# # Adapter-plus-LoRA kernel: third sample split at half its contraction between plain fp32 and hi/lo fp32r, with the start-up schedule of ACT, DVE and PE reordered

A Trainium2 kernel in raw Bass, reviewed for correctness before it was run.

## The reference

~~~python
import numpy as np
import jax
import jax.numpy as jnp
def _softmax(x, axis=-1):
    return jax.nn.softmax(x, axis=axis)
def _gelu(x):
    return jax.nn.gelu(x, approximate=True)
def _silu(x):
    return jax.nn.silu(x)
def _sigmoid(x):
    return jax.nn.sigmoid(x)
def _layernorm(x, axis=-1, eps=1e-05):
    m = jnp.mean(x, axis=axis, keepdims=True)
    v = jnp.var(x, axis=axis, keepdims=True)
    return (x - m) / jnp.sqrt(v + eps)
def _scatter_add(tgt, idx, src, axis=0):
    return tgt.at[idx].add(src)
def _segment_sum(src, seg, n):
    return jax.ops.segment_sum(src, seg, n)
kernel_name = 'mk_adaln_ffn_d1_seqx_r8_a91e5d'
def setup_inputs(seed: int=0):
    np.random.seed(seed)
    _w = jnp.asarray
    def _rec_inputs():
        import jax
        import jax.numpy as jnp
        _rk = jax.random.key(seed)
        x = -7.109e-05 + 0.9999 * jax.random.normal(jax.random.fold_in(_rk, 1), (8, 128, 512), jnp.float32)
        _lenS = 128 - jax.random.randint(jax.random.fold_in(_rk, 7), (8,), 0, max(1, 128 // 4) + 1, jnp.int32)
        _lenS2 = 128 - jax.random.randint(jax.random.fold_in(_rk, 8), (8,), 0, max(1, 128 // 4) + 1, jnp.int32)
        itok_B_1_14 = jax.random.randint(jax.random.fold_in(_rk, 11), (8,), 1, 15, jnp.int32)
        return (x, itok_B_1_14)
    x, itok_B_1_14 = _rec_inputs()
    def _L0_cond_setup():
        import jax, jax.numpy as jnp
        import numpy as np
        B, S, D_IN = (8, 256, 512)
        A, D_OUT = (16, 512)
        key = jax.random.key(seed)
        k1, k2, k3 = jax.random.split(key, 3)
        x = jax.random.normal(k1, (B, S, D_IN), dtype=jnp.float32)
        weight = jax.random.normal(k2, (A, D_OUT, D_IN), dtype=jnp.float32) * 0.02
        adapter_ids = jax.random.randint(k3, (B,), 0, A, dtype=jnp.int64)
        return {'x': x, 'weight': weight, 'adapter_ids': adapter_ids}
    _L0_cond_all = _L0_cond_setup()
    _L0_cond_in = {k: v for k, v in _L0_cond_all.items() if k in ('weight',)}
    del _L0_cond_all
    def _L0_ffn_setup():
        import jax, jax.numpy as jnp
        import numpy as np
        IMAGE_START_POS = 34
        Q_START = IMAGE_START_POS + 72 + 1
        Q_END = -1
        LORA_ALPHA = 32
        LORA_RANK = 16
        SCALING = LORA_ALPHA / LORA_RANK
        key = jax.random.key(seed)
        ks = jax.random.split(key, 7)
        B_, S, D, O, E, R = (4, 256, 512, 512, 8, LORA_RANK)
        s = 0.02
        return {'x': jax.random.normal(ks[0], (B_, S, D), jnp.float32), 'W': jax.random.normal(ks[1], (O, D), jnp.float32) * s, 'b': jax.random.normal(ks[2], (O,), jnp.float32) * s, 'A': jax.random.normal(ks[3], (E, R, D), jnp.float32) * s, 'B': jax.random.normal(ks[4], (E, O, R), jnp.float32) * s, 'router_W': jax.random.normal(ks[5], (E, D), jnp.float32) * s, 'router_b': jax.random.normal(ks[6], (E,), jnp.float32) * s}
    _L0_ffn_all = _L0_ffn_setup()
    _L0_ffn_in = {k: v for k, v in _L0_ffn_all.items() if k in ('W', 'b', 'A', 'B', 'router_W', 'router_b')}
    del _L0_ffn_all
    return {'x': x, 'itok_B_1_14': itok_B_1_14, 'L0_cond_weight': _L0_cond_in['weight'], 'L0_ffn_W': _L0_ffn_in['W'], 'L0_ffn_b': _L0_ffn_in['b'], 'L0_ffn_A': _L0_ffn_in['A'], 'L0_ffn_B': _L0_ffn_in['B'], 'L0_ffn_router_W': _L0_ffn_in['router_W'], 'L0_ffn_router_b': _L0_ffn_in['router_b']}
def reference(x, itok_B_1_14, L0_cond_weight, L0_ffn_W, L0_ffn_b, L0_ffn_A, L0_ffn_B, L0_ffn_router_W, L0_ffn_router_b):
    import jax
    import jax.numpy as jnp
    def _L0_cond_ref(x, weight, adapter_ids):
        import jax, jax.numpy as jnp
        import numpy as np
        B, S, D_IN = (8, 256, 512)
        A, D_OUT = (16, 512)
        w = weight[adapter_ids]
        return jnp.einsum('bij,bkj->bik', x, w)
    def _L0_ffn_ref(x, W, b, A, B, router_W, router_b):
        import jax, jax.numpy as jnp
        import numpy as np
        IMAGE_START_POS = 34
        Q_START = IMAGE_START_POS + 72 + 1
        Q_END = -1
        LORA_ALPHA = 32
        LORA_RANK = 16
        SCALING = LORA_ALPHA / LORA_RANK
        x_q = x[:, Q_START:Q_END, :]
        q = x_q.mean(axis=1)
        logits = q @ router_W.T + router_b
        routing = jax.nn.softmax(logits, axis=-1)
        base = x @ W.T + b
        t = jnp.einsum('bsd,erd->bser', x, A)
        lora = jnp.einsum('bser,eor,be->bso', t, B, routing) * SCALING
        return base + lora
    x = x + _L0_ffn_ref(_L0_cond_ref(x, L0_cond_weight, itok_B_1_14), L0_ffn_W, L0_ffn_b, L0_ffn_A, L0_ffn_B, L0_ffn_router_W, L0_ffn_router_b)
    return x
_drawn_inputs = setup_inputs
def setup_inputs(seed=0):
    import zlib
    import numpy as np
    out = dict(_drawn_inputs(seed))
    spreads = {}
    factors = {'L0_ffn_b': 2.909,
     'L0_ffn_A': 4.662,
     'L0_ffn_B': 4.658,
     'L0_ffn_router_W': 8.0,
     'L0_ffn_router_b': 8.0}
    for name, (base, spread) in spreads.items():
        noise = np.random.default_rng([zlib.crc32(name.encode()), seed]).standard_normal(out[name].shape)
        drawn = base * np.exp(spread * noise) if base else spread * noise
        out[name] = jnp.asarray(drawn.astype(out[name].dtype))
    for name, factor in factors.items():
        out[name] = (out[name] * factor).astype(out[name].dtype)
    return out
~~~

## The kernel before

This version passed the check below.

~~~python
from contextlib import ExitStack
import concourse.bass as bass
from concourse import mybir
P = 128
F32 = mybir.dt.float32
F32R = mybir.dt.float32r
BF16 = mybir.dt.bfloat16
ALU = mybir.AluOpType
ACT = mybir.ActivationFunctionType
AX = mybir.AxisListType
Q_START, Q_END = 107, 127
LORA_SCALE = 2.0
CONSTS = 44
def adapter_lora_kernel(nc, xT, ids, wcT, azT, bT, consts, out):
    B, _, C, S = xT.shape
    D = C * P
    NADAPT = wcT.shape[0]
    E = (CONSTS - C) // (C + 1)
    R = P // E
    PAIRS = B // 2
    N2 = 2 * S
    RAW = 3
    WARM_UPS = 9
    assert S == P and C == 4 and B == 8
    with ExitStack() as ctx:
        def sb(name, shape, dt=F32):
            return ctx.enter_context(nc.sbuf_tensor(name, shape, dt))
        def psum(name):
            return ctx.enter_context(nc.psum_tensor(name, [P, D], F32))
        def sem(name):
            return ctx.enter_context(nc.semaphore(name))
        xT_raw = sb("xT_raw", [P, B, C, S])
        wc_raw = sb("wc_raw", [P, B, C, D])
        az_raw = sb("az_raw", [P, C + 1, C, P])
        b_raw = sb("b_raw", [P, D])
        const = sb("const", [P, CONSTS])
        xT_hi = [sb(f"xT_hi{n}", [P, C, S], F32R) for n in range(2)]
        xT_lo = [sb(f"xT_lo{n}", [P, C, S], F32R) for n in range(2)]
        wc_hi = [sb(f"wc_hi{n}", [P, C, D], F32R) for n in range(2)]
        wc_lo = [sb(f"wc_lo{n}", [P, C, D], F32R) for n in range(2)]
        az_hi = sb("az_hi", [P, C + 1, C, P], F32R)
        az_lo = sb("az_lo", [P, C + 1, C, P], F32R)
        b_hi = sb("b_hi", [P, D], F32R)
        b_lo = sb("b_lo", [P, D], F32R)
        ident = sb("ident", [P, P])
        ones = sb("ones", [P, P])
        mask = sb("mask", [P, E])
        warm = sb("warm", [P, D], BF16)
        junk = sb("junk", [P, 1])
        y_sb = sb("y_sb", [P, D])
        yT_hi = [sb(f"yT_hi{n}", [P, C, 2, S], F32R) for n in range(2)]
        yT_lo = [sb(f"yT_lo{n}", [P, C, 2, S], F32R) for n in range(2)]
        q = sb("q", [P, 2, C])
        prod = sb("prod", [P, 2, C, E])
        part = sb("part", [P, 2, E])
        logit = sb("logit", [P, 2, E])
        nmax = sb("nmax", [P, 2])
        expd = sb("expd", [P, 2, E])
        esum = sb("esum", [P, 2])
        rsum = sb("rsum", [P, 2])
        picked = sb("picked", [P, 2, E])
        rout = sb("rout", [P, 2])
        tsT_hi = sb("tsT_hi", [P, 2, S], F32R)
        tsT_lo = sb("tsT_lo", [P, 2, S], F32R)
        o_sb = sb("o_sb", [P, PAIRS, C, 2, S])
        ps_y = psum("ps_y")
        ps_yT = psum("ps_yT")
        ps_t = psum("ps_t")
        ps_l = psum("ps_l")
        ps_o = [psum(f"ps_o{c}") for c in range(C)]
        rw = const[:, 0:C * E]
        rbias = const[:, C * E:C * E + E]
        bias = const[:, C * E + E:CONSTS]
        x_in = [sem(f"x{b}_in") for b in range(B)]
        CHUNKS = [C if b < RAW else 2 for b in range(B)]
        wc_in = [[sem(f"wc{b}_in{n}") for n in range(CHUNKS[b])] for b in range(B)]
        az_in = [sem(f"az{n}_in") for n in range(C + 1)]
        b_in = sem("b_in")
        const_in = sem("const_in")
        stored = [sem(f"stored{g}") for g in range(PAIRS - 1)]
        last_stored = [sem(f"last_stored{c}") for c in range(C)]
        warm_ready = sem("warm_ready")
        ident_zeroed = sem("ident_zeroed")
        ident_ready = sem("ident_ready")
        mask_set = sem("mask_set")
        mask_ready = sem("mask_ready")
        ones_ready = sem("ones_ready")
        az_hi_ready = sem("az_hi_ready")
        az_lo_ready = sem("az_lo_ready")
        b_hi_ready = sem("b_hi_ready")
        b_lo_ready = sem("b_lo_ready")
        xT_hi_ready = sem("xT_hi_ready")
        xT_lo_ready = sem("xT_lo_ready")
        wc_hi_ready = sem("wc_hi_ready")
        wc_lo_ready = sem("wc_lo_ready")
        y_done = sem("y_done")
        y_copied = sem("y_copied")
        yT_done = sem("yT_done")
        yT_hi_ready = sem("yT_hi_ready")
        yT_lo_ready = sem("yT_lo_ready")
        q_ready = sem("q_ready")
        prod_ready = sem("prod_ready")
        part_ready = sem("part_ready")
        logit_done = sem("logit_done")
        logit_ready = sem("logit_ready")
        nmax_ready = sem("nmax_ready")
        exp_ready = sem("exp_ready")
        rsum_ready = sem("rsum_ready")
        rout_ready = sem("rout_ready")
        t_done = sem("t_done")
        tsT_hi_ready = sem("tsT_hi_ready")
        tsT_lo_ready = sem("tsT_lo_ready")
        o_done = [sem(f"o_done{c}") for c in range(C)]
        o_ready = [sem(f"o_ready{c}") for c in range(C)]
        HALF = C // 2
        def flat(t):
            return t.rearrange("p c s -> p (c s)")
        def per_chunk(t):
            return t.rearrange("p (c s) -> p c s", c=C)
        def chunks_of(b, n):
            per = C // CHUNKS[b]
            return slice(per * n, per * (n + 1))
        def halves_split(b, h):
            return 2 * (b - RAW) + h + 1
        block = ctx.enter_context(nc.Block())
        @block.sync
        def _(sp):
            _, a = nc.values_load_multi_w_load_instructions(ids, engines=[mybir.EngineType.SP], min_val=0,
                                                            max_val=NADAPT - 1)
            def load_wc(b):
                for n in range(CHUNKS[b]):
                    sp.dma_start(wc_raw[:, b, chunks_of(b, n), :].rearrange("p c o -> p (c o)"),
                                 wcT[bass.ds(a[b], 1), :, chunks_of(b, n), :].rearrange("a p c o -> (a p) (c o)"))\
                        .then_inc(wc_in[b][n], 16)
            def load_x(b):
                sp.dma_start(xT_raw[:, b], xT[b]).then_inc(x_in[b], 16)
            load_wc(0)
            load_wc(1)
            load_x(2)
            load_wc(2)
            for n in range(2, C + 1):
                sp.dma_start(az_raw[:, n], azT[n]).then_inc(az_in[n], 16)
            sp.dma_start(b_raw[:], bT).then_inc(b_in, 16)
            for b in range(RAW, B):
                load_x(b)
                load_wc(b)
            for g in range(PAIRS - 1):
                for c in range(C):
                    sp.wait_ge(o_ready[c], g + 1)
                sp.dma_start(out[g], o_sb[:, g].rearrange("p c b s -> p c (b s)")).then_inc(stored[g], 16)
            for c in range(C):
                sp.wait_ge(o_ready[c], PAIRS)
                sp.dma_start(out[PAIRS - 1, :, c], o_sb[:, PAIRS - 1, c].rearrange("p b s -> p (b s)"))\
                    .then_inc(last_stored[c], 16)
            for g in range(PAIRS - 1):
                sp.wait_ge(stored[g], 16)
            for c in range(C):
                sp.wait_ge(last_stored[c], 16)
        @block.gpsimd
        def _(pool):
            nc.gpsimd.memset(ident[:], 0.0).then_inc(ident_zeroed, 1)
            nc.gpsimd.memset(mask[:], LORA_SCALE).then_inc(mask_set, 1)
            nc.gpsimd.memset(ones[:], 1.0).then_inc(ones_ready, 1)
            pool.wait_ge(ident_zeroed, 1)
            nc.gpsimd.affine_select(out=ident[:], in_=ident[:], compare_op=ALU.not_equal, fill=1.0, base=0,
                                    pattern=[[-1, P]], channel_multiplier=1).then_inc(ident_ready, 1)
            pool.wait_ge(mask_set, 1)
            nc.gpsimd.affine_select(out=mask[:], in_=mask[:], compare_op=ALU.is_ge, fill=0.0, base=0,
                                    pattern=[[-R, E]], channel_multiplier=1).then_inc(mask_set, 1)
            pool.wait_ge(mask_set, 2)
            nc.gpsimd.affine_select(out=mask[:], in_=mask[:], compare_op=ALU.is_ge, fill=0.0, base=R - 1,
                                    pattern=[[R, E]], channel_multiplier=-1).then_inc(mask_ready, 1)
        @block.scalar
        def _(act):
            copy = nc.scalar.copy
            def hi_az(n):
                act.wait_ge(az_in[n], 16)
                copy(flat(az_hi[:, n]), flat(az_raw[:, n])).then_inc(az_hi_ready, 1)
            def hi_b():
                act.wait_ge(b_in, 16)
                copy(b_hi[:], b_raw[:]).then_inc(b_hi_ready, 1)
            def copy_y(b, bank):
                act.wait_ge(y_done, b + 1)
                copy(y_sb[:], bank[:]).then_inc(y_copied, 1)
            def hi_yT(b):
                act.wait_ge(yT_done, b + 1)
                copy(yT_hi[b // 2 % 2][:, :, b % 2, :], per_chunk(ps_yT[:])).then_inc(yT_hi_ready, 1)
            def hi_x(b):
                act.wait_ge(x_in[b], 16)
                copy(flat(xT_hi[b % 2][:]), flat(xT_raw[:, b])).then_inc(xT_hi_ready, 1)
            def hi_wc(b):
                for h in range(2):
                    act.wait_ge(wc_in[b][h], 16)
                    copy(flat(wc_hi[b % 2][:, chunks_of(b, h), :]), flat(wc_raw[:, b, chunks_of(b, h), :]))\
                        .then_inc(wc_hi_ready, 1)
            def exponent(g):
                act.wait_ge(nmax_ready, g + 1)
                for i in range(2):
                    nc.scalar.activation(expd[:, i, :], logit[:, i, :], ACT.Exp, bias=nmax[:, i:i + 1], scale=1.0,
                                         accum_out=esum[:, i:i + 1]).then_inc(exp_ready, 1)
            def hi_tsT(g):
                act.wait_ge(rout_ready, 2 * g + 2)
                act.wait_ge(t_done, g + 1)
                for i in range(2):
                    nc.scalar.activation(tsT_hi[:, i, :], ps_t[:, i * S:(i + 1) * S], ACT.Copy,
                                         scale=rout[:, i:i + 1]).then_inc(tsT_hi_ready, 1)
            act.dma_start(xT_raw[:, 0], xT[0]).then_inc(x_in[0], 16)
            for n in range(2):
                act.dma_start(az_raw[:, n], azT[n]).then_inc(az_in[n], 16)
            act.dma_start(const[:], consts).then_inc(const_in, 16)
            act.dma_start(xT_raw[:, 1], xT[1]).then_inc(x_in[1], 16)
            act.wait_ge(warm_ready, 1)
            nc.scalar.activation(junk[:], warm[:, 0:1], ACT.Exp)
            hi_az(0)
            hi_az(1)
            copy_y(0, ps_y)
            hi_yT(0)
            copy_y(1, ps_o[3])
            hi_yT(1)
            copy_y(2, ps_y)
            hi_az(2)
            exponent(0)
            hi_az(3)
            hi_b()
            hi_yT(2)
            hi_tsT(0)
            hi_az(4)
            for b in (3, 4):
                hi_x(b)
                hi_wc(b)
            copy_y(3, ps_y)
            hi_yT(3)
            hi_x(5)
            hi_wc(5)
            for g in range(1, PAIRS - 1):
                exponent(g)
                copy_y(2 * g + 2, ps_y)
                hi_tsT(g)
                hi_yT(2 * g + 2)
                if 2 * g + 4 < B:
                    hi_x(2 * g + 4)
                    hi_wc(2 * g + 4)
                copy_y(2 * g + 3, ps_y)
                hi_yT(2 * g + 3)
                if 2 * g + 5 < B:
                    hi_x(2 * g + 5)
                    hi_wc(2 * g + 5)
            exponent(PAIRS - 1)
            hi_tsT(PAIRS - 1)
        @block.vector
        def _(dve):
            tt = nc.vector.tensor_tensor
            stt = nc.vector.scalar_tensor_tensor
            def lo_az(n):
                dve.wait_ge(az_hi_ready, n + 1)
                tt(flat(az_lo[:, n]), flat(az_raw[:, n]), flat(az_hi[:, n]).bitcast(F32), ALU.subtract)\
                    .then_inc(az_lo_ready, 1)
            def lo_b():
                dve.wait_ge(b_hi_ready, 1)
                tt(b_lo[:], b_raw[:], b_hi[:].bitcast(F32), ALU.subtract).then_inc(b_lo_ready, 1)
            def lo_x(b):
                dve.wait_ge(xT_hi_ready, b - RAW + 1)
                tt(flat(xT_lo[b % 2][:]), flat(xT_raw[:, b]), flat(xT_hi[b % 2][:]).bitcast(F32), ALU.subtract)\
                    .then_inc(xT_lo_ready, 1)
            def lo_wc(b):
                for h in range(2):
                    part_h = chunks_of(b, h)
                    dve.wait_ge(wc_hi_ready, halves_split(b, h))
                    tt(flat(wc_lo[b % 2][:, part_h, :]), flat(wc_raw[:, b, part_h, :]),
                       flat(wc_hi[b % 2][:, part_h, :]).bitcast(F32), ALU.subtract).then_inc(wc_lo_ready, 1)
            def lo_yT(b):
                pair, i = b // 2 % 2, b % 2
                dve.wait_ge(yT_hi_ready, b + 1)
                tt(yT_lo[pair][:, :, i, :], per_chunk(ps_yT[:]), yT_hi[pair][:, :, i, :].bitcast(F32),
                   ALU.subtract).then_inc(yT_lo_ready, 1)
                nc.vector.tensor_reduce(q[:, i, :], per_chunk(ps_yT[:])[:, :, Q_START:Q_END], AX.X, ALU.add)\
                    .then_inc(q_ready, 1)
            def router_parts(g):
                dve.wait_ge(q_ready, 2 * g + 2)
                tt(prod[:].rearrange("p b c e -> p (b c) e"),
                   q[:].rearrange("p b c -> p (b c)").unsqueeze(2).to_broadcast([P, 2 * C, E]),
                   rw.unsqueeze(1).to_broadcast([P, 2, C * E]).rearrange("p b (c e) -> p b c e", c=C), ALU.mult)\
                    .then_inc(prod_ready, 1)
                dve.wait_ge(prod_ready, g + 1)
                nc.vector.tensor_reduce(part[:], prod[:].rearrange("p b c e -> p b e c"), AX.X, ALU.add)\
                    .then_inc(part_ready, 1)
            def logits(g):
                dve.wait_ge(logit_done, g + 1)
                stt(out=logit[:], in0=ps_l[:, 0:2 * E].rearrange("p (b e) -> p b e", b=2),
                    scalar=1.0 / (Q_END - Q_START), in1=rbias.unsqueeze(1).to_broadcast([P, 2, E]), op0=ALU.mult,
                    op1=ALU.add).then_inc(logit_ready, 1)
                dve.wait_ge(logit_ready, g + 1)
                nc.vector.tensor_reduce(nmax[:], logit[:], AX.X, ALU.max, negate=True).then_inc(nmax_ready, 1)
            def routing(g):
                dve.wait_ge(exp_ready, 2 * g + 2)
                nc.vector.reciprocal(rsum[:], esum[:]).then_inc(rsum_ready, 1)
                dve.wait_ge(rsum_ready, g + 1)
                for i in range(2):
                    stt(out=picked[:, i, :], in0=expd[:, i, :], scalar=rsum[:, i:i + 1], in1=mask[:], op0=ALU.mult,
                        op1=ALU.mult, accum_out=rout[:, i:i + 1]).then_inc(rout_ready, 1)
            def lo_tsT(g):
                dve.wait_ge(tsT_hi_ready, 2 * g + 2)
                for i in range(2):
                    stt(out=tsT_lo[:, i, :], in0=ps_t[:, i * S:(i + 1) * S], scalar=rout[:, i:i + 1],
                        in1=tsT_hi[:, i, :].bitcast(F32), op0=ALU.mult, op1=ALU.subtract).then_inc(tsT_lo_ready, 1)
            def finish(g, c):
                dve.wait_ge(o_done[c], g + 1)
                stt(out=o_sb[:, g, c], in0=ps_o[c][:, 0:N2].rearrange("p (b s) -> p b s", b=2),
                    scalar=bias[:, c:c + 1], in1=xT_raw[:, 2 * g:2 * g + 2, c, :], op0=ALU.add, op1=ALU.add)\
                    .then_inc(o_ready[c], 1)
            nc.vector.memset(warm[:], 0.0).then_inc(warm_ready, 1)
            lo_az(0)
            lo_az(1)
            lo_yT(0)
            lo_yT(1)
            dve.wait_ge(const_in, 16)
            router_parts(0)
            lo_az(2)
            logits(0)
            lo_az(3)
            dve.wait_ge(mask_ready, 1)
            routing(0)
            lo_b()
            lo_yT(2)
            lo_tsT(0)
            lo_az(4)
            lo_x(3)
            lo_wc(3)
            dve.wait_ge(x_in[0], 16)
            dve.wait_ge(x_in[1], 16)
            for c in range(3):
                finish(0, c)
            lo_x(4)
            lo_wc(4)
            lo_yT(3)
            for g in range(1, PAIRS):
                router_parts(g)
                finish(g - 1, 3)
                if 2 * g + 3 < B:
                    lo_wc(2 * g + 3)
                logits(g)
                if 2 * g + 3 < B:
                    lo_x(2 * g + 3)
                routing(g)
                lo_tsT(g)
                if 2 * g + 2 < B:
                    lo_yT(2 * g + 2)
                if g == 1:
                    dve.wait_ge(x_in[2], 16)
                finish(g, 0)
                finish(g, 1)
                if 2 * g + 4 < B:
                    lo_x(2 * g + 4)
                    lo_wc(2 * g + 4)
                finish(g, 2)
                if 2 * g + 3 < B:
                    lo_yT(2 * g + 3)
            finish(PAIRS - 1, 3)
        @block.tensor
        def _(pe):
            mm = nc.tensor.matmul
            def y_raw(b, c, bank):
                pe.wait_ge(wc_in[b][c], 16)
                last = mm(bank[:], xT_raw[:, b, c, :], wc_raw[:, b, c, :], start=(c == 0), stop=(c == C - 1))
                if c == C - 1:
                    last.then_inc(y_done, 1)
            def y_split(b, c):
                i = b % 2
                if c == 0:
                    pe.wait_ge(xT_lo_ready, b - RAW + 1)
                if c % HALF == 0:
                    pe.wait_ge(wc_lo_ready, halves_split(b, c // HALF))
                mm(ps_y[:], xT_hi[i][:, c, :], wc_hi[i][:, c, :], start=(c == 0), stop=False)
                mm(ps_y[:], xT_hi[i][:, c, :], wc_lo[i][:, c, :], start=False, stop=False)
                last = mm(ps_y[:], xT_lo[i][:, c, :], wc_hi[i][:, c, :], start=False, stop=(c == C - 1))
                if c == C - 1:
                    last.then_inc(y_done, 1)
            def transpose_y(b):
                pe.wait_ge(y_copied, b + 1)
                if b > 0:
                    pe.wait_ge(q_ready, b)
                for c in range(C):
                    last = nc.tensor.transpose(ps_yT[:, c * S:(c + 1) * S], y_sb[:, c * P:(c + 1) * P], ident[:])
                last.then_inc(yT_done, 1)
            def products(g, n, bank, stop):
                pair = g % 2
                for c in range(C):
                    for k, (stat, mov) in enumerate(((az_hi, yT_hi), (az_lo, yT_hi), (az_hi, yT_lo))):
                        last = mm(bank[:, 0:N2], stat[:, n, c, :], mov[pair][:, c].rearrange("p b s -> p (b s)"),
                                  start=(c == 0 and k == 0), stop=(stop and c == C - 1 and k == 2))
                return last
            def project_t(g):
                pe.wait_ge(yT_lo_ready, 2 * g + 2)
                products(g, 0, ps_t, True).then_inc(t_done, 1)
            def base(g, c):
                if g > 0:
                    pe.wait_ge(o_ready[c], g)
                products(g, c + 1, ps_o[c], False)
            def lora(g, c):
                pe.wait_ge(tsT_lo_ready, 2 * g + 2)
                cols = slice(c * P, (c + 1) * P)
                for k, (stat, mov) in enumerate(((b_hi, tsT_hi), (b_lo, tsT_hi), (b_hi, tsT_lo))):
                    last = mm(ps_o[c][:, 0:N2], stat[:, cols], mov[:].rearrange("p b s -> p (b s)"), start=False,
                              stop=(k == 2))
                last.then_inc(o_done[c], 1)
            def logits(g):
                pe.wait_ge(part_ready, g + 1)
                mm(ps_l[:, 0:2 * E], ones[:], part[:].rearrange("p b e -> p (b e)"), start=True, stop=True)\
                    .then_inc(logit_done, 1)
            pe.wait_ge(warm_ready, 1)
            for _ in range(WARM_UPS):
                mm(ps_l[:], warm[:, 0:P], warm[:], start=True, stop=True)
            pe.wait_ge(x_in[0], 16)
            for c in range(C):
                y_raw(0, c, ps_y)
            pe.wait_ge(x_in[1], 16)
            for c in range(C):
                y_raw(1, c, ps_o[3])
                if c == 1:
                    pe.wait_ge(ident_ready, 1)
                    transpose_y(0)
            pe.wait_ge(x_in[2], 16)
            for c in range(C):
                y_raw(2, c, ps_y)
                if c == 1:
                    transpose_y(1)
            pe.wait_ge(az_lo_ready, 1)
            project_t(0)
            pe.wait_ge(ones_ready, 1)
            logits(0)
            pe.wait_ge(az_lo_ready, 2)
            base(0, 0)
            transpose_y(2)
            pe.wait_ge(az_lo_ready, 3)
            base(0, 1)
            pe.wait_ge(az_lo_ready, 4)
            base(0, 2)
            pe.wait_ge(b_lo_ready, 1)
            for c in range(3):
                lora(0, c)
            for c in range(C):
                y_split(3, c)
            pe.wait_ge(az_lo_ready, 5)
            base(0, 3)
            transpose_y(3)
            lora(0, 3)
            for g in range(1, PAIRS - 1):
                y_split(2 * g + 2, 0)
                y_split(2 * g + 2, 1)
                project_t(g)
                logits(g)
                y_split(2 * g + 2, 2)
                y_split(2 * g + 2, 3)
                base(g, 0)
                transpose_y(2 * g + 2)
                base(g, 1)
                lora(g, 0)
                lora(g, 1)
                for c in range(C):
                    y_split(2 * g + 3, c)
                base(g, 2)
                transpose_y(2 * g + 3)
                lora(g, 2)
                base(g, 3)
                lora(g, 3)
            g = PAIRS - 1
            project_t(g)
            logits(g)
            for c in range(3):
                base(g, c)
            for c in range(3):
                lora(g, c)
            base(g, 3)
            lora(g, 3)
def kernel(x, itok_B_1_14, L0_cond_weight, L0_ffn_W, L0_ffn_b, L0_ffn_A, L0_ffn_B, L0_ffn_router_W,
           L0_ffn_router_b):
    import numpy as np
    import concourse.bacc as bacc
    from concourse.bass_utils import run_bass_kernel_spmd
    x, wc, w, bias, a, b, rw, rb = (np.asarray(v) for v in (
        x, L0_cond_weight, L0_ffn_W, L0_ffn_b, L0_ffn_A, L0_ffn_B, L0_ffn_router_W, L0_ffn_router_b))
    nb, s, d = x.shape
    c = d // P
    e, r, _ = a.shape
    def contraction_first(m):
        m = np.moveaxis(m.reshape(*m.shape[:-1], c, P), (-1, -2), (-3, -2))
        return np.ascontiguousarray(m)
    az = np.concatenate([a.reshape(e * r, d), w]).reshape(c + 1, P, d)
    consts = np.concatenate([contraction_first(rw).reshape(P, c * e), np.broadcast_to(rb.reshape(1, e), (P, e)),
                             bias.reshape(c, P).T], axis=1)
    arrays = {
        "xT": contraction_first(x),
        "ids": np.ascontiguousarray(np.asarray(itok_B_1_14).reshape(1, nb)),
        "wcT": contraction_first(wc),
        "azT": contraction_first(az),
        "bT": np.ascontiguousarray(b.transpose(0, 2, 1).reshape(e * r, d)),
        "consts": np.ascontiguousarray(consts),
    }
    nc = bacc.Bacc("TRN2", target_bir_lowering=False, num_devices=1)
    args = [nc.dram_tensor(f"in_{n}_dram", v.shape, mybir.dt.from_np(v.dtype), kind="ExternalInput").ap()
            for n, v in arrays.items()]
    out = nc.dram_tensor("out_0_dram", (nb // 2, P, c, 2 * s), F32, kind="ExternalOutput").ap()
    adapter_lora_kernel(nc, *args, out)
    got = run_bass_kernel_spmd(nc, [{f"in_{n}_dram": v for n, v in arrays.items()}], core_ids=[0])
    outT = got.results[0]["out_0_dram"].reshape(nb // 2, P, c, 2, s)
    return np.ascontiguousarray(outT.transpose(0, 3, 4, 2, 1).reshape(nb, s, d))
~~~

## The change

The kernel applies each sample's adapter matrix, then the base projection and routed LoRA, and adds the residual. The change shortens the start-up. Sample 2 now does contraction chunks 0 and 1 as plain fp32 matmuls and chunks 2 and 3 as three-product hi/lo fp32r matmuls in the same PSUM group. The ACT, DVE and PE programs of the first pair are reordered around that. There are more warm-up matmuls, and the runtime bounds check on the loaded adapter ids is dropped.

~~~diff
--- before.py
+++ after.py
@@ -18,10 +18,10 @@
     E = (CONSTS - C) // (C + 1)
     R = P // E
     PAIRS = B // 2
     N2 = 2 * S
-    RAW = 3
-    WARM_UPS = 9
+    RAW = 2
+    WARM_UPS = 15
     assert S == P and C == 4 and B == 8
     with ExitStack() as ctx:
         def sb(name, shape, dt=F32):
             return ctx.enter_context(nc.sbuf_tensor(name, shape, dt))
@@ -71,9 +71,9 @@
         rw = const[:, 0:C * E]
         rbias = const[:, C * E:C * E + E]
         bias = const[:, C * E + E:CONSTS]
         x_in = [sem(f"x{b}_in") for b in range(B)]
-        CHUNKS = [C if b < RAW else 2 for b in range(B)]
+        CHUNKS = [C if b <= RAW else 2 for b in range(B)]
         wc_in = [[sem(f"wc{b}_in{n}") for n in range(CHUNKS[b])] for b in range(B)]
         az_in = [sem(f"az{n}_in") for n in range(C + 1)]
         b_in = sem("b_in")
         const_in = sem("const_in")
@@ -119,15 +119,22 @@
             return t.rearrange("p (c s) -> p c s", c=C)
         def chunks_of(b, n):
             per = C // CHUNKS[b]
             return slice(per * n, per * (n + 1))
+        def half_of(h):
+            return slice(HALF * h, HALF * (h + 1))
+        def split_chunks(b):
+            return slice(HALF if b == RAW else 0, C)
+        def split_halves(b):
+            return range(1 if b == RAW else 0, 2)
         def halves_split(b, h):
-            return 2 * (b - RAW) + h + 1
+            return 2 * (b - RAW) + h
         block = ctx.enter_context(nc.Block())
         @block.sync
         def _(sp):
-            _, a = nc.values_load_multi_w_load_instructions(ids, engines=[mybir.EngineType.SP], min_val=0,
-                                                            max_val=NADAPT - 1)
+            _, a = nc.values_load_multi_w_load_instructions(
+                ids, engines=[mybir.EngineType.SP], min_val=0, max_val=NADAPT - 1,
+                skip_runtime_bounds_check_because="each load of an adapter checks its own address against the table")
             def load_wc(b):
                 for n in range(CHUNKS[b]):
                     sp.dma_start(wc_raw[:, b, chunks_of(b, n), :].rearrange("p c o -> p (c o)"),
                                  wcT[bass.ds(a[b], 1), :, chunks_of(b, n), :].rearrange("a p c o -> (a p) (c o)"))\
@@ -186,13 +193,16 @@
                 act.wait_ge(yT_done, b + 1)
                 copy(yT_hi[b // 2 % 2][:, :, b % 2, :], per_chunk(ps_yT[:])).then_inc(yT_hi_ready, 1)
             def hi_x(b):
                 act.wait_ge(x_in[b], 16)
-                copy(flat(xT_hi[b % 2][:]), flat(xT_raw[:, b])).then_inc(xT_hi_ready, 1)
+                copy(flat(xT_hi[b % 2][:, split_chunks(b)]), flat(xT_raw[:, b, split_chunks(b)]))\
+                    .then_inc(xT_hi_ready, 1)
             def hi_wc(b):
-                for h in range(2):
-                    act.wait_ge(wc_in[b][h], 16)
-                    copy(flat(wc_hi[b % 2][:, chunks_of(b, h), :]), flat(wc_raw[:, b, chunks_of(b, h), :]))\
+                for h in split_halves(b):
+                    per = CHUNKS[b] // 2
+                    for n in range(per * h, per * (h + 1)):
+                        act.wait_ge(wc_in[b][n], 16)
+                    copy(flat(wc_hi[b % 2][:, half_of(h), :]), flat(wc_raw[:, b, half_of(h), :]))\
                         .then_inc(wc_hi_ready, 1)
             def exponent(g):
                 act.wait_ge(nmax_ready, g + 1)
                 for i in range(2):
@@ -216,19 +226,22 @@
             copy_y(0, ps_y)
             hi_yT(0)
             copy_y(1, ps_o[3])
             hi_yT(1)
-            copy_y(2, ps_y)
+            hi_x(2)
+            hi_wc(2)
             hi_az(2)
             exponent(0)
+            hi_b()
+            copy_y(2, ps_y)
+            hi_tsT(0)
+            hi_yT(2)
             hi_az(3)
-            hi_b()
-            hi_yT(2)
-            hi_tsT(0)
+            hi_x(3)
+            hi_wc(3)
             hi_az(4)
-            for b in (3, 4):
-                hi_x(b)
-                hi_wc(b)
+            hi_x(4)
+            hi_wc(4)
             copy_y(3, ps_y)
             hi_yT(3)
             hi_x(5)
             hi_wc(5)
@@ -259,13 +272,14 @@
                 dve.wait_ge(b_hi_ready, 1)
                 tt(b_lo[:], b_raw[:], b_hi[:].bitcast(F32), ALU.subtract).then_inc(b_lo_ready, 1)
             def lo_x(b):
                 dve.wait_ge(xT_hi_ready, b - RAW + 1)
-                tt(flat(xT_lo[b % 2][:]), flat(xT_raw[:, b]), flat(xT_hi[b % 2][:]).bitcast(F32), ALU.subtract)\
-                    .then_inc(xT_lo_ready, 1)
+                own = split_chunks(b)
+                tt(flat(xT_lo[b % 2][:, own]), flat(xT_raw[:, b, own]), flat(xT_hi[b % 2][:, own]).bitcast(F32),
+                   ALU.subtract).then_inc(xT_lo_ready, 1)
             def lo_wc(b):
-                for h in range(2):
-                    part_h = chunks_of(b, h)
+                for h in split_halves(b):
+                    part_h = half_of(h)
                     dve.wait_ge(wc_hi_ready, halves_split(b, h))
                     tt(flat(wc_lo[b % 2][:, part_h, :]), flat(wc_raw[:, b, part_h, :]),
                        flat(wc_hi[b % 2][:, part_h, :]).bitcast(F32), ALU.subtract).then_inc(wc_lo_ready, 1)
             def lo_yT(b):
@@ -314,23 +328,26 @@
             lo_yT(0)
             lo_yT(1)
             dve.wait_ge(const_in, 16)
             router_parts(0)
+            lo_x(2)
+            lo_wc(2)
+            logits(0)
             lo_az(2)
-            logits(0)
-            lo_az(3)
             dve.wait_ge(mask_ready, 1)
             routing(0)
             lo_b()
+            lo_tsT(0)
             lo_yT(2)
-            lo_tsT(0)
-            lo_az(4)
+            lo_az(3)
+            dve.wait_ge(x_in[0], 16)
+            dve.wait_ge(x_in[1], 16)
+            finish(0, 0)
+            finish(0, 1)
             lo_x(3)
             lo_wc(3)
-            dve.wait_ge(x_in[0], 16)
-            dve.wait_ge(x_in[1], 16)
-            for c in range(3):
-                finish(0, c)
+            lo_az(4)
+            finish(0, 2)
             lo_x(4)
             lo_wc(4)
             lo_yT(3)
             for g in range(1, PAIRS):
@@ -365,9 +382,9 @@
                 if c == C - 1:
                     last.then_inc(y_done, 1)
             def y_split(b, c):
                 i = b % 2
-                if c == 0:
+                if c == split_chunks(b).start:
                     pe.wait_ge(xT_lo_ready, b - RAW + 1)
                 if c % HALF == 0:
                     pe.wait_ge(wc_lo_ready, halves_split(b, c // HALF))
                 mm(ps_y[:], xT_hi[i][:, c, :], wc_hi[i][:, c, :], start=(c == 0), stop=False)
@@ -419,26 +436,28 @@
                 if c == 1:
                     pe.wait_ge(ident_ready, 1)
                     transpose_y(0)
             pe.wait_ge(x_in[2], 16)
-            for c in range(C):
-                y_raw(2, c, ps_y)
-                if c == 1:
-                    transpose_y(1)
+            y_raw(2, 0, ps_y)
+            transpose_y(1)
+            y_raw(2, 1, ps_y)
             pe.wait_ge(az_lo_ready, 1)
             project_t(0)
             pe.wait_ge(ones_ready, 1)
             logits(0)
+            y_split(2, 2)
+            y_split(2, 3)
             pe.wait_ge(az_lo_ready, 2)
             base(0, 0)
             transpose_y(2)
             pe.wait_ge(az_lo_ready, 3)
             base(0, 1)
+            pe.wait_ge(b_lo_ready, 1)
+            lora(0, 0)
+            lora(0, 1)
             pe.wait_ge(az_lo_ready, 4)
             base(0, 2)
-            pe.wait_ge(b_lo_ready, 1)
-            for c in range(3):
-                lora(0, c)
+            lora(0, 2)
             for c in range(C):
                 y_split(3, c)
             pe.wait_ge(az_lo_ready, 5)
             base(0, 3)
~~~

## The check

The check is the build for the chip, then a run in the instruction-level simulator with its race detector on. The run must end, and the outputs must be finite and agree with the reference within bounds. The ways it can end:

A. it passes
B. a data race: two accesses to the same memory (SBUF, PSUM or DRAM) that nothing orders, a PSUM bank conflict among them
C. a semaphore race: a wait that different increments can meet, or an increment or clear that is not ordered with a wait and can change what the wait sees
D. deadlock or hang: instructions wait on each other for ever, whether the build finds the cycle, the simulator stops, or the run times out
E. NaN or inf turns up in an output or on the way
F. wrong values: finite, but they differ from the reference by more than the check allows
G. a read of memory that was never written or still holds another tile's data, or an access out of bounds
H. the build refuses the kernel: no space, an operand or instruction that the hardware rules do not allow, or a check of the builder such as low-precision accumulation
I. the chip stops the program with an error

## The review, before the run

**Semaphore counts with RAW = 2.**
- `xT_hi_ready` and `xT_lo_ready` rise once per sample 2..7. The wait `b - RAW + 1` gives 1..6, which matches.
- `wc_hi_ready` and `wc_lo_ready` rise once for sample 2 (`split_halves(2)` is `range(1, 2)`) and twice for each later sample.
- `halves_split` is `2 * (b - RAW) + h`. It gives 1 for (2, 1), 2 and 3 for sample 3, and 4 and 5 for sample 4. Each value equals the running total.
- ACT and DVE both visit samples in the order 2, 3, 4, 5, 6, 7, and one engine increments each of these semaphores.

**Sample 2's waits.** `y_split(2, 2)` takes the `xT_lo_ready` wait because `split_chunks(2).start` is 2. It takes `wc_lo_ready >= 1` because `c % HALF == 0`. `hi_wc(2)` has `per = 2` and waits for `wc_in[2][2]` and `wc_in[2][3]`, the chunks that `half_of(1)` copies. For samples with two chunks, `per = 1` and half h waits for chunk h.

**ps_y accumulation.** `y_raw(2, 0)` starts the bank, and `y_raw(2, 1)` and both `y_split` calls use `start=False`. `y_split(2, 3)` increments `y_done` to 3. The work in between goes to `ps_yT`, `ps_t` and `ps_l`, which are other banks, so no start clears the open group. `y_raw(2, 0)` follows `transpose_y(0)`, which waited for `y_copied >= 1`. `y_split(3, 0)` follows `transpose_y(2)`, which waited for 3.

**Reuse of the slot-0 split buffers, the newest hazard.** Sample 4 overwrites what sample 2 used.
- ACT runs `copy_y(2, ps_y)`, which waits for `y_done >= 3`, before `hi_x(4)` and `hi_wc(4)`. PE's reads of the hi buffers are therefore over.
- DVE's reads of the hi buffers are over too, since PE waited for the lo results before raising `y_done`.
- `lo_x(4)` and `lo_wc(4)` wait for ACT's copies of sample 4, so PE's reads of the lo buffers are ordered by the same chain.

**Other buffers under the new order.**
- `y_sb`: `copy_y(2)` still follows `hi_yT(1)`, and `copy_y(3)` follows `hi_yT(2)`; each waited for `yT_done`.
- `ps_yT`: `transpose_y(b)` still waits for `q_ready >= b`.
- `ps_o[3]`: `base(0, 3)` follows `transpose_y(1)`, which waited for the copy out of that bank.
- `ps_t` and `tsT_*`: `lora(0, c)` waits for `tsT_lo_ready` before `project_t(1)`, and `hi_tsT(1)` waits for `t_done >= 2`.
- Residual input: `x_in[0]` and `x_in[1]` are waited for before `finish(0, 0)`, and `x_in[2]` before `finish(1, 0)`. `x_in[3]` arrives through `lo_x(3)`.
- `az`: the bases wait for 2, 3, 4, 5 and the splits run in order 0..4. `b_lo_ready` precedes `lora(0, 0)`.

**Deadlock.**
- `exponent(0)` needs DVE `logits(0)`. That needs PE `logits(0)` and `lo_wc(2)`, whose ACT copies come earlier.
- `copy_y(2)` needs `y_split(2, 3)`, which needs `lo_x(2)` and `lo_wc(2)`.
- `hi_tsT(0)` needs `routing(0)`, which needs `lo_az(2)` and `exponent(0)`, both already supplied.
- `lo_yT(2)` needs `transpose_y(2)`, behind `base(0, 0)` and `y_copied >= 3`.
- `lo_az(3)` follows `hi_yT(2)`, and `base(0, 2)` needs it only after `lora(0, 1)`.
- `lo_x(3)` follows `finish(0, 1)`, which needs `lora(0, 1)`, not `base(0, 2)`.
- `finish(0, 2)` needs `lora(0, 2)`, whose last wait is `az_lo_ready >= 4`.

The chain closes and the steady loop is unchanged.

**Shapes, space, numerics.** The slices `[:, 2:4]` of contiguous tiles flatten legally. The tensor and semaphore counts are unchanged, since `b <= RAW` still covers samples 0..2. Half of sample 2 takes the hi/lo arithmetic that samples 3..7 already pass with. The extra warm-ups only rewrite `ps_l`, which `logits(0)` restarts.

**Least trusted place.** The keyword `skip_runtime_bounds_check_because` cannot be confirmed from the code. If the loader does not accept it, the build fails. The ids lie in 1..14 against 16 adapters, so dropping the check cannot cause an out-of-range access.

A 0.90, B 0.03, C 0.01, D 0.01, E 0.005, F 0.01, G 0.005, H 0.025, I 0.005
Forecast: A

## The result

The version failed with a data race.

~~~text
RaceCondition: Single-core race (core 0)
WRITE(xT_raw) without proper synchronization with prior op WRITE(xT_raw) that updates x2_in to 16, but this WRITE only waited on x2_in >= 0. Both are SDMA packets (numbered per (queue, engine) ring, over the whole run, in the order their producers registered them): prior is packets on HWDGE queue of SP (qSPDynamicHW) engines 0,1,2,3,4,5,6,7,8,9,10,11,12,13,14,15 (#8 on engine 0); current is packets on HWDGE queue of SP (qSPDynamicHW) engines 0,1,2,3,4,5,6,7,8,9,10,11,12,13,14,15 (#17 on engine 0): same ring (engine 0), but no packet from #8 up to (not including) #17 carries DMB or WB, and a bi [cut]
Prior Instruction I-111 :  SP DMACopy out=[dt.float32@xT_raw_set+1024:[[4096, 128], [1, 512]]] in=[dt.float32@in_xT_dram_set+131072:[[512, 128], [1, 512]]] queue=qSPDynamicHW mode=Copy oob_is_err=True cce_op=AluOpType.bypass single_packet=False ant_dge_precooked=True  update:S[x2_in]+=16
Current Instruction I-136 :  SP DMACopy out=[dt.float32@xT_raw_set+1024:[[4096, 128], [1, 512]]] in=[dt.float32@in_xT_dram_set+131072:[[512, 128], [1, 512]]] queue=qSPDynamicHW mode=Copy oob_is_err=True cce_op=AluOpType.bypass single_packet=False ant_dge_precooked=True  update:S[x2_in]+=16
~~~

## The repair

A later version passed the same check. Against the failing version:

~~~diff
--- before.py
+++ after.py
@@ -148,7 +148,7 @@
             for n in range(2, C + 1):
                 sp.dma_start(az_raw[:, n], azT[n]).then_inc(az_in[n], 16)
             sp.dma_start(b_raw[:], bT).then_inc(b_in, 16)
-            for b in range(RAW, B):
+            for b in range(RAW + 1, B):
                 load_x(b)
                 load_wc(b)
             for g in range(PAIRS - 1):
~~~

## Why

**The fault.** The change sets `RAW = 2`, but leaves the SP block's load loop as it was: `for b in range(RAW, B):` with `load_x(b)` and `load_wc(b)`. With `RAW = 3` that loop covered samples 3..7. With `RAW = 2` it covers 2..7. SP has already loaded sample 2 explicitly, with `load_x(2)` and `load_wc(2)` before the `azT` loads. Sample 2 is therefore loaded twice.

**How the message comes about.** SP issues these loads on its queue in this order:
- `load_wc(0)` and `load_wc(1)` are four DMAs each, numbers 0 to 7.
- `load_x(2)` is number 8.
- `load_wc(2)` is four DMAs, 9 to 12.
- `azT` for n = 2, 3, 4 is 13 to 15, and `bT` is 16.
- The loop's first `load_x(b)`, with b = 2, is number 17.

This matches the tool's "#8 on engine 0" and "#17 on engine 0", if each DMA takes one number on that ring and the id load takes none.

The printed operands agree. Both instructions write `xT_raw` at offset 1024, which is 2 × C × S = 2 × 512. Both read `xT` at 131072, which is 2 × 128 × 512. Both add 16 to `x2_in`.

SP waits on nothing between the two, so the tool says the second "only waited on x2_in >= 0". Being on the same ring does not help, because no packet between them carries a barrier.

**The same error elsewhere.** The loop's `load_wc(2)` also writes `wc_raw[:, 2]` again and raises each `wc_in[2][n]` to 32. Nothing makes the reloads wait for the readers of sample 2 either, and no reader waits for 32. The readers are `y_raw(2, ...)` on PE, `hi_x(2)` and `hi_wc(2)` on ACT, `lo_x(2)` and `lo_wc(2)` on DVE, and `finish(1, c)`. The waits for 16 on `x_in[2]` and `wc_in[2][n]` can also be met by a mixture of increments from both loads. The tool stopped at the write against write pair, so none of these was reported.

**The repair.** One line changes: `for b in range(RAW + 1, B):`. The loop again covers 3..7. Each slice of `xT_raw` and `wc_raw` then has one writer, and each `x_in` and `wc_in` semaphore gets one increment of 16, so a wait for 16 means that load has landed. This is a cure and does not merely silence the check: the redundant write is gone and no wait was added to order it.

**What has nothing to do with it.** The repair leaves alone the half split of sample 2, the new `halves_split`, the reordered ACT, DVE and PE programs, `WARM_UPS = 15` and `skip_runtime_bounds_check_because`. The repaired version passed with all of them.

**Not settled.** The message is cut. Whether the failing version's output would have agreed with the reference, had the run gone on, is not shown (not run).

## On a chip

Usually the second load would only rewrite identical bytes from the same DRAM source and cost an extra 1.25 MiB of traffic ahead of sample 3. Harm to values is possible in principle: the Trainium skill's "DMA: Bandwidth & Descriptors" says one queue does not order the completion of two DMAs, and that two DMAs in flight on one semaphore can satisfy a wait before the first has fully landed. A reader of sample 2 could then see unloaded partitions, if some engines ran at least nine DMAs of this queue ahead of others, the distance from #8 to #17 (not run).

## The review in hindsight

The review missed the fault. Its section "Semaphore counts with RAW = 2" recounted `xT_hi_ready`, `xT_lo_ready`, `wc_hi_ready` and `wc_lo_ready`, but not the DMA semaphores `x_in` and `wc_in`.

It closed the residual input with "`x_in[2]` before `finish(1, 0)`". That treats 16 as the final value, without checking that only one load raises the semaphore.

It did follow `RAW` into `CHUNKS` ("`b <= RAW` still covers samples 0..2") but not into SP's `range(RAW, B)`, which the diff does not show because it did not change. Listing every use of `RAW` in the whole file and expanding that range to 2..7 would have put `load_x(2)` beside the explicit one a few lines above.

The least trusted place, the `skip_runtime_bounds_check_because` keyword, proved harmless: both this version and the repaired one got past the build with it. The checks on `ps_y`, the split buffers and deadlock are consistent with the repaired version, which kept all that code and passed.

## What to carry to other kernels

When a constant that bounds loops is changed, find every use of it in the whole kernel, including lines outside the diff, and write out each range with the new number. For every DMA destination, list all the issues that write it: one slice written twice with no wait between was reported as a race here, though both writes were on one queue and carried identical bytes. For each wait for 16 on a DMA semaphore, check whether more than one load can have raised it by then.
